# A change to a kernel

A Trainium2 kernel in Tile for eight cores. Each change is traced through the code before it is run; then its result is given, and at the end why.

## The inputs

From the reference program:

~~~python
kernel_name = 'mk_seq_preln_d2_jaxref_r8_ab8d63'
~~~

The reference program's inputs, by name, type and shape, before any split over the cores:

~~~text
L0_attn_x: bfloat16 [1, 1024, 256]
L0_attn_Wq: bfloat16 [256, 256]
L0_attn_Wk: bfloat16 [256, 256]
L0_attn_Wv: bfloat16 [256, 256]
L0_attn_Wo: bfloat16 [256, 256]
L0_ffn_w_gate_up: bfloat16 [2048, 256]
L0_ffn_w_down: bfloat16 [256, 1024]
L1_attn_wq: bfloat16 [256, 2048]
L1_attn_wk: bfloat16 [256, 512]
L1_attn_wv: bfloat16 [256, 512]
L1_attn_wo: bfloat16 [2048, 256]
L1_ffn_w_fc: bfloat16 [1024, 256]
L1_ffn_w_proj: bfloat16 [256, 1024]
~~~

## The kernel

This version passes the check below.

~~~python
import numpy as np
import ml_dtypes
from concourse import mybir
import concourse.bass as bass
ACT = mybir.ActivationFunctionType
ALU = mybir.AluOpType
AX = mybir.AxisListType
BF = mybir.dt.bfloat16
F32 = mybir.dt.float32
G = [list(range(8))]
ALL = ("core_a", "core_b", "hbm")
def input_shard_spec():
    return {
        "L0_attn_x": (None, ALL, None),
        "L0_ffn_w_gate_up": (ALL, None),
        "L0_ffn_w_down": (None, ALL),
        "L1_attn_wq": (None, ALL),
        "L1_attn_wk": (None, ALL),
        "L1_attn_wv": (None, ALL),
        "L1_ffn_w_fc": (ALL, None),
        "L1_ffn_w_proj": (None, ALL),
    }
def _bf(a):
    return np.ascontiguousarray(np.asarray(a, np.float32).astype(ml_dtypes.bfloat16))
def _tables():
    t = np.arange(1024, dtype=np.float32)
    fr = (np.float32(10000.0) ** (-np.arange(0, 64, 2, dtype=np.float32) / np.float32(64))).astype(np.float32)
    th = np.outer(fr, t).astype(np.float32)
    cos, sin = np.cos(th), np.sin(th)
    cosT = np.concatenate([cos] * 4, 0)
    sinT = np.concatenate([-sin, sin, -sin, sin], 0)
    return cosT, sinT
def kernel(tc, ins, outs):
    nc = tc.nc
    out = outs[0]
    V, S, P, T, SP = nc.vector, nc.scalar, nc.gpsimd, nc.tensor, nc.sync
    E = mybir.EngineType
    cos_np, sin_np = _tables()
    tabs_d = nc.inline_tensor(_bf(np.stack([cos_np, sin_np], 1)), name="ropetab")
    consts_np = np.zeros((128, 384), np.float32)
    consts_np[:, 0:128] = np.eye(128)
    neg = np.where(np.triu(np.ones((128, 128))) > 0, 0.0, -1e30)
    consts_np[:, 128:256] = neg
    consts_np[:, 256:384] = neg
    consts_d = nc.inline_tensor(_bf(consts_np), name="constsb")
    with tc.sbuf_pool(name="w", bufs=1) as wp, tc.sbuf_pool(name="rot", bufs=3) as rp, \
         tc.psum_pool(name="psS", bufs=2) as pS, tc.psum_pool(name="psB", bufs=2) as pB, \
         tc.psum_pool(name="psO", bufs=2) as pO, \
         tc.manual_schedule(engines={E.PE, E.Activation, E.DVE, E.Pool, E.SP}):
        def psS():
            return pS.tile([128, 1024], F32, name="s", tag="s")
        def psB(cols=512, dt=F32):
            return pB.tile([128, cols], dt, name="b", tag="b")
        def psO(cols=512, dt=F32):
            return pO.tile([128, cols], dt, name="o", tag="o")
        def sb(shape, nm, dt=BF):
            return wp.tile(shape, dt, name=nm)
        xs = sb([128, 256], "xs")
        cst = sb([128, 384], "cst")
        wgu, wdn = sb([128, 2, 256], "wgu"), sb([128, 2, 128], "wdn")
        wfc, wpj = sb([128, 256], "wfc"), sb([128, 2, 128], "wpj")
        wq0, wk0, wv0, wo0 = (sb([128, 2, 256], n) for n in ("wq0", "wk0", "wv0", "wo0"))
        wq1, wk1, wv1 = sb([128, 2, 256], "wq1"), sb([128, 2, 64], "wk1"), sb([128, 2, 64], "wv1")
        tabs, wo1 = sb([128, 2, 1024], "tabs"), sb([128, 16, 256], "wo1")
        r2 = lambda n: ins[n].rearrange("(t p) f -> p t f", p=128)
        ident, neg2 = cst[:, 0:128], cst[:, 128:384]
        SP.dma_start(out=xs[:], in_=ins["L0_attn_x"][0])
        SP.dma_start(out=cst[:], in_=consts_d[:, :])
        SP.dma_start(out=wgu[:], in_=r2("L0_ffn_w_gate_up"))
        SP.dma_start(out=wdn[:], in_=r2("L0_ffn_w_down"))
        SP.dma_start(out=wfc[:], in_=ins["L1_ffn_w_fc"][:, :])
        SP.dma_start(out=wpj[:], in_=r2("L1_ffn_w_proj"))
        SP.dma_start(out=wk0[:], in_=r2("L0_attn_Wk"))
        SP.dma_start(out=wq0[:], in_=r2("L0_attn_Wq"))
        S.preload_act_table_set("natural_log_exp_and_others")
        e5, e6 = sb([128, 1], "e5", F32), sb([128, 1], "e6", F32)
        onesf = sb([128, 128], "onesf", F32)
        clc = sb([128, 2], "clc", F32)
        CL = float((128.0 - 1e-6) / 128.0)
        junk = sb([128, 512], "junk")
        vS = sb([128, 8, 65], "vS")
        V.memset(junk[:], 0.25)
        V.memset(e5[:], 1e-5)
        V.memset(e6[:], 1e-6)
        V.memset(onesf[:], 1.0)
        V.memset(clc[:, 0:1], CL)
        V.memset(clc[:, 1:2], -CL)
        def warm(n, mk=psO):
            d = mk()
            for _ in range(n):
                T.matmul(d[:, 0:512], lhsT=junk[:, 0:128], rhs=junk[:], start=True, stop=True)
        def stats(src, nm):
            st = sb([128, 6], "st" + nm, F32)
            mv = sb([128, 2], "mv" + nm, F32)
            V.bn_stats(st[:], src)
            V.bn_aggr(mv[:], st[:])
            return mv
        def rstd(var, eps, nm):
            rs = sb([128, 1], "rs" + nm, F32)
            S.activation(rs[:], var, ACT.Ln, bias=eps[:])
            S.activation(rs[:], rs[:], ACT.Exp, scale=-0.5)
            return rs
        def norm(src, nm, eps):
            mv = stats(src, nm)
            rs = rstd(mv[:, 1:2], eps, nm)
            y = sb([128, 256], "y" + nm)
            V.tensor_scalar(y[:], src, mv[:, 0:1], rs[:], ALU.subtract, ALU.mult)
            return y
        def transp2(src, mk):
            pt = mk(256, BF)
            for i in range(2):
                T.transpose(pt[:, i * 128:(i + 1) * 128], src[:, i * 128:(i + 1) * 128], ident)
            return pt
        two = lambda ap: ap.rearrange("p (n f) -> p n f", n=2)
        warm(7)
        xn = norm(xs[:], "1", e5)
        xall = sb([128, 8, 256], "xall")
        w0m, w0a = sb([128, 772], "w0m"), sb([128, 8, 772], "w0a")
        gs = sb([128, 2], "gs", F32)
        pw = psB(768, BF)
        for o in range(2):
            for k in range(2):
                T.transpose(pw[:, k * 256 + o * 128:k * 256 + o * 128 + 128], wgu[:, o, k * 128:(k + 1) * 128], ident)
        for k in range(2):
            T.transpose(pw[:, 512 + k * 128:640 + k * 128], wdn[:, k, :], ident)
        S.copy(w0m[:, 0:768], pw[:])
        V.tensor_reduce(gs[:, 0:1], wfc[:], axis=AX.X, op=ALU.add, apply_absolute_value=True)
        V.tensor_reduce(gs[:, 1:2], wpj[:], axis=AX.XY, op=ALU.add, apply_absolute_value=True)
        V.tensor_copy(w0m[:, 768:770], gs[:])
        V.tensor_tensor(w0m[:, 770:772], gs[:], w0m[:, 768:770], ALU.subtract)
        with tc.collective(replica_groups=G, shared_outs=[xall[:], w0a[:]], sems=2) as cc:
            ra, rb = cc.sems
            i1 = cc.remote_dma_broadcast_einops(xall[:], xn[:], remote_sem=ra, repeat="R p f -> S p R f")
            i2 = cc.remote_dma_broadcast_einops(w0a[:], w0m[:], remote_sem=rb, repeat="R p f -> S p R f")
            cc.wait_inc(ra, i1, acquire=[xall[:]])
            cc.wait_inc(rb, i2, acquire=[w0a[:]])
        P.memset(vS[:], 1.0)
        V.memset(wv0[:, 0, 0:1], 0.0)
        SP.dma_start(out=wv0[:], in_=r2("L0_attn_Wv"))
        SP.dma_start(out=wo0[:], in_=r2("L0_attn_Wo"))
        pt = transp2(xn[:], psO)
        xnT = sb([128, 2, 128], "xnT")
        S.copy(xnT[:], two(pt[:]))
        pw2 = psB(512, BF)
        for k in range(2):
            T.transpose(pw2[:, k * 128:(k + 1) * 128], wfc[:, k * 128:(k + 1) * 128], ident)
            T.transpose(pw2[:, 256 + k * 128:384 + k * 128], wpj[:, k, :], ident)
        wT1 = sb([128, 512], "wT1")
        S.copy(wT1[:], pw2[:])
        warm(6)
        Gh, Gl, Th, Tl = (sb([128, 2, 256], n) for n in ("Gh", "Gl", "Th", "Tl"))
        for m in range(2):
            g_ = psB(256)
            for r in range(8):
                T.matmul(g_[:], lhsT=xall[:, r, m * 128:(m + 1) * 128], rhs=xall[:, r, :], start=r == 0, stop=r == 7)
            S.copy(Gh[:, m, :], g_[:])
            V.tensor_tensor(Gl[:, m, :], g_[:], Gh[:, m, :], ALU.subtract)
        sc0 = float(1.0 / np.sqrt(8.0))
        warm(1)
        ts = [psO(256), psO(256)]
        n = 0
        for src in (Gh, Gl):
            for k in range(2):
                for m in range(2):
                    T.matmul(ts[m][:], lhsT=src[:, k, m * 128:(m + 1) * 128], rhs=wk0[:, k, :], start=n == 0, stop=n == 3)
                n += 1
        for m in range(2):
            S.activation(Th[:, m, :], ts[m][:], ACT.Copy, scale=-sc0)
            V.scalar_tensor_tensor(Tl[:, m, :], ts[m][:], -sc0, Th[:, m, :], ALU.mult, ALU.subtract)
        warm(2)
        ss = [psB(256), psB(256)]
        n = 0
        for src in (Th, Tl):
            for k in range(2):
                for m in range(2):
                    T.matmul(ss[m][:], lhsT=wq0[:, k, m * 128:(m + 1) * 128], rhs=src[:, k, :], start=n == 0, stop=n == 3)
                n += 1
        pv = psO(256)
        for f in range(2):
            for k in range(2):
                T.matmul(pv[:, f * 128:(f + 1) * 128], lhsT=wv0[:, k, f * 128:(f + 1) * 128], rhs=xnT[:, k, :], start=k == 0, stop=k == 1)
        vT = sb([128, 2, 128], "vT")
        A, wos, B = (sb([128, 2, 256], n) for n in ("A", "wos", "B"))
        mn, sm, rsm = (sb([128, 2], n, F32) for n in ("mn", "sm", "rsm"))
        for m in range(2):
            V.tensor_reduce(mn[:, m:m + 1], ss[m][:], axis=AX.X, op=ALU.min)
        for m in range(2):
            S.activation(A[:, m, :], ss[m][:], ACT.Exp, bias=mn[:, m:m + 1], scale=-1.0, accum_out=sm[:, m:m + 1])
        S.copy(vT[:], two(pv[:]))
        for m in range(2):
            V.reciprocal(rsm[:, m:m + 1], sm[:, m:m + 1])
            V.tensor_scalar(wos[:, m, :], wo0[:, m, :], rsm[:, m:m + 1], None, ALU.mult)
        warm(4)
        bs = [psB(256), psB(256)]
        for k in range(2):
            for m in range(2):
                T.matmul(bs[m][:], lhsT=A[:, k, m * 128:(m + 1) * 128], rhs=wos[:, k, :], start=k == 0, stop=k == 1)
        S.copy(B[:, 0, :], bs[0][:])
        V.tensor_copy(B[:, 1, :], bs[1][:])
        warm(1)
        p_ = psO(256)
        for k in range(2):
            T.matmul(p_[:], lhsT=vT[:, k, :], rhs=B[:, k, :], start=k == 0, stop=k == 1)
        x1 = sb([128, 256], "x1", F32)
        V.tensor_tensor(x1[:], p_[:], xs[:], ALU.add)
        SP.dma_start(out=wq1[:], in_=r2("L1_attn_wq"))
        SP.dma_start(out=wk1[:], in_=r2("L1_attn_wk"))
        SP.dma_start(out=wv1[:], in_=r2("L1_attn_wv"))
        SP.dma_start(out=tabs[:], in_=tabs_d[:, :, :])
        SP.dma_start(out=wo1[:], in_=r2("L1_attn_wo"))
        gsum, gam, thr, nthr = (sb([128, 2], n, F32) for n in ("gsum", "gam", "thr", "nthr"))
        x1n = norm(x1[:], "2", e5)
        S.preload_act_table_set("silu_and_others")
        warm(8)
        pt = transp2(x1n[:], psO)
        x1T = sb([128, 2, 128], "x1T")
        warm(1)
        V.tensor_copy(x1T[:], two(pt[:]))
        V.tensor_reduce(gsum[:], w0a[:, :, 768:772].rearrange("p r (h t) -> p t r h", h=2), axis=AX.XY, op=ALU.add)
        pgt, pup = psS(), psS()
        def gu(dst, t, j):
            for k in range(2):
                T.matmul(dst[:, j * 128:(j + 1) * 128], lhsT=w0a[:, t // 2, k * 256 + (t % 2) * 128:k * 256 + (t % 2) * 128 + 128],
                         rhs=x1T[:, k, :], start=k == 0, stop=k == 1)
        sg, h0 = sb([128, 1024], "sg"), sb([128, 1024], "h0")
        for hf in range(4):
            for j in range(2 * hf, 2 * hf + 2):
                gu(pgt, j, j)
            for j in range(2 * hf, 2 * hf + 2):
                gu(pup, 8 + j, j)
            sl = slice(hf * 256, hf * 256 + 256)
            S.activation(sg[:, sl], pgt[:, sl], ACT.Silu)
            V.tensor_tensor(h0[:, sl], pup[:, sl], sg[:, sl], ALU.mult)
        S.preload_act_table_set("natural_log_exp_and_others")
        pg = psB(2)
        T.matmul(pg[:], lhsT=onesf[:], rhs=gsum[:], start=True, stop=True)
        warm(1)
        p_ = psO(256)
        for i in range(8):
            T.matmul(p_[:], lhsT=h0[:, i * 128:(i + 1) * 128], rhs=w0a[:, i, 512:768], start=i == 0, stop=i == 7)
        V.tensor_scalar(gam[:], pg[:], 1.0 / (1024 * 256), None, ALU.mult)
        V.tensor_scalar(thr[:], gam[:], 1e-6, 0.5, ALU.add, ALU.mult)
        V.tensor_scalar(nthr[:], thr[:], -1.0, None, ALU.mult)
        x2 = sb([128, 256], "x2", F32)
        V.tensor_tensor(x2[:], p_[:], x1[:], ALU.add)
        x2n = norm(x2[:], "3", e5)
        warm(8)
        pt = transp2(x2n[:], psO)
        x2T = sb([128, 2, 128], "x2T")
        V.tensor_copy(x2T[:], two(pt[:]))
        warm(9)
        w1m, lt = sb([128, 512], "w1m"), sb([128, 512], "lt")
        for i in range(2):
            sl = slice(i * 256, i * 256 + 256)
            V.tensor_scalar(lt[:, sl], wT1[:, sl], nthr[:, i:i + 1], None, ALU.is_lt)
            V.scalar_tensor_tensor(w1m[:, sl], wT1[:, sl], thr[:, i:i + 1], lt[:, sl], ALU.is_gt, ALU.subtract)
        wqs = sb([128, 2, 4, 2, 32], "wqs")
        wqv = wq1[:].rearrange("p k (h a j) -> p k h a j", h=4, a=2)
        wkd = sb([128, 2, 2, 2, 64], "wkd")
        for k in range(2):
            for a in range(2):
                P.tensor_copy(wqs[:, k, :, a, :], wqv[:, k, :, 1 - a, :])
        for k in range(2):
            P.tensor_copy(wkd[:, k, 0], wk1[:, k, :].unsqueeze(1).to_broadcast([128, 2, 64]))
            for a in range(2):
                P.tensor_copy(wkd[:, k, 1, :, a * 32:a * 32 + 32], wk1[:, k, (1 - a) * 32:(1 - a) * 32 + 32].unsqueeze(1).to_broadcast([128, 2, 32]))
        xT, w1a = sb([128, 8, 2, 128], "xT"), sb([128, 8, 512], "w1a")
        with tc.collective(replica_groups=G, shared_outs=[xT[:], w1a[:]], sems=2) as cc:
            ra, rb = cc.sems
            i1 = cc.remote_dma_broadcast_einops(xT[:], x2T[:], remote_sem=ra, repeat="R p k f -> S p R k f")
            i2 = cc.remote_dma_broadcast_einops(w1a[:], w1m[:], remote_sem=rb, repeat="R p f -> S p R f")
            cc.wait_inc(ra, i1, acquire=[xT[:]])
            cc.wait_inc(rb, i2, acquire=[w1a[:]])
        qT = sb([128, 8, 2, 128], "qT")
        kT = sb([128, 1024], "kT")
        aT = sb([128, 8, 2, 128], "aT")
        wq_f = [wq1[:].rearrange("p k (m f) -> p k m f", m=2), wqs[:].rearrange("p k (m h) a j -> p k m (h a j)", m=2)]
        def projk(c):
            k_ = psB()
            for v in range(2):
                for k in range(2):
                    T.matmul(k_[:, v * 256:(v + 1) * 256], lhsT=wkd[:, k, v].rearrange("p r f -> p (r f)"), rhs=xT[:, 2 * c:2 * c + 2, k, :], start=k == 0, stop=k == 1)
            t3 = rp.tile([128, 2, 256], BF, name="t3", tag="t3")
            V.tensor_tensor(t3[:], two(k_[:]), tabs[:, :, c * 256:(c + 1) * 256], ALU.mult)
            V.tensor_tensor(kT[:, c * 256:(c + 1) * 256], t3[:, 0, :], t3[:, 1, :], ALU.add)
        tq = {}
        def projq(c, v, adder):
            q_ = psB()
            for m in range(2):
                for k in range(2):
                    T.matmul(q_[:, m * 256:(m + 1) * 256], lhsT=wq_f[v][:, k, m, :], rhs=xT[:, 2 * c:2 * c + 2, k, :], start=k == 0, stop=k == 1)
            t = rp.tile([128, 2, 256], BF, name=f"t{v}", tag=f"t{v}")
            cs = tabs[:, v, c * 256:(c + 1) * 256]
            V.tensor_tensor(t[:], two(q_[:]), cs.unsqueeze(1).to_broadcast([128, 2, 256]), ALU.mult)
            tq[v] = t[:].rearrange("p m (r f) -> p r m f", r=2)
            if v == 1:
                for r in range(2):
                    adder.tensor_tensor(qT[:, 2 * c + r], tq[0][:, r], tq[1][:, r], ALU.add)
        def vproj():
            v_ = psB()
            for r in range(8):
                for k in range(2):
                    T.matmul(v_[:, r * 64:(r + 1) * 64], lhsT=xT[:, r, k, :], rhs=wv1[:, k, :], start=k == 0, stop=k == 1)
            V.tensor_copy(vS[:, :, 0:64], v_[:].rearrange("p (r f) -> p r f", r=8))
        sc1 = 0.125
        blocks = [(j, kt) for j in range(8) for kt in range(j + 1)]
        pairs = [blocks[i:i + 2] for i in range(0, 36, 2)]
        o_t = {}
        def scores(p):
            sp = psS()
            s5 = sp[:].rearrange("p (g t c) -> p g t c", g=2, t=2)
            for t, (j, kt) in enumerate(pairs[p]):
                for g in range(2):
                    T.matmul(s5[:, g, t], lhsT=kT[64 * g:64 * g + 64, kt * 128:(kt + 1) * 128],
                             rhs=qT[64 * g:64 * g + 64, j].rearrange("p m f -> p (m f)"), start=True, stop=j != kt)
                if j == kt:
                    for g in range(2):
                        T.matmul(s5[:, g, t], lhsT=ident, rhs=neg2, start=False, stop=True)
            pt = rp.tile([128, 2, 2, 2, 128], BF, name="pt", tag="pt")
            S.activation(pt[:].rearrange("p g t m f -> p (g t m f)"), sp[:], ACT.Exp, scale=sc1)
            return pt
        pend = []
        def flush():
            while pend:
                j, an = pend.pop(0)
                tp = psB(256, BF)
                for m in range(2):
                    T.transpose(tp[:, m * 128:(m + 1) * 128], an[:, 128 * m:128 * m + 128], ident)
                V.tensor_copy(aT[:, j], two(tp[:]))
        def pvmm(p, pt):
            done = []
            for t, (j, kt) in enumerate(pairs[p]):
                if kt == 0:
                    o_t[j] = psO(260)
                o3 = o_t[j][:].rearrange("p (h f) -> p h f", h=4)
                for g in range(2):
                    for m in range(2):
                        T.matmul(o3[:, 2 * m + g, :], lhsT=pt[:, g, t, m, :], rhs=vS[:, kt, :], start=kt == 0 and g == 0 and m == 0, stop=kt == j,
                                 skip_group_check=True)
                if kt == j:
                    done.append(j)
            flush()
            for j in done:
                o3 = o_t[j][:].rearrange("p (h f) -> p h f", h=4)
                rec = rp.tile([128, 4], F32, name="rec", tag="rec")
                V.reciprocal(rec[:], o3[:, :, 64])
                an = rp.tile([128, 256], BF, name="an", tag="an")
                V.tensor_tensor(an[:].rearrange("p (h f) -> p h f", h=4), o3[:, :, 0:64], rec[:].unsqueeze(2).to_broadcast([128, 4, 64]), ALU.mult)
                pend.append((j, an))
        def chunk(c, adder):
            return [lambda: projk(c), lambda: projq(c, 0, adder), lambda: projq(c, 1, adder)]
        side = {1: chunk(2, P)[0:1], 2: chunk(2, P)[1:2], 3: chunk(2, P)[2:3],
                5: chunk(3, P)[0:1], 6: chunk(3, P)[1:2], 7: chunk(3, P)[2:3]}
        for f in chunk(0, V):
            f()
        pts = {0: scores(0)}
        for f in chunk(1, V):
            f()
        vproj()
        for p in range(18):
            if p + 1 < 18:
                pts[p + 1] = scores(p + 1)
            for f in side.get(p, []):
                f()
            pvmm(p, pts.pop(p))
        flush()
        warm(8)
        oT = sb([128, 8, 256], "oT")
        with tc.collective(replica_groups=G, shared_outs=[oT[:]], sems=1) as cc:
            (recv,) = cc.sems
            inc = cc.remote_dma_broadcast_einops(oT[:], aT[:].rearrange("p s m f -> p s (m f)"), remote_sem=recv, rearrange="R p S f -> S p R f")
            cc.wait_inc(recv, inc, acquire=[oT[:]])
        p_ = psB(256)
        for t in range(16):
            T.matmul(p_[:], lhsT=oT[:, t // 2, (t % 2) * 128:(t % 2) * 128 + 128], rhs=wo1[:, t, :], start=t == 0, stop=t == 15)
        x3 = sb([128, 256], "x3", F32)
        V.tensor_tensor(x3[:], p_[:], x2[:], ALU.add)
        mv4 = stats(x3[:], "4")
        rs4 = rstd(mv4[:, 1:2], e6, "4")
        S.preload_act_table_set("gelu_and_others")
        y4, z4 = sb([128, 256], "y4"), sb([128, 256], "z4")
        g4, cp4, sl4 = sb([128, 1], "g4", F32), sb([128, 2], "cp4", F32), sb([128, 1], "sl4", F32)
        V.tensor_scalar(y4[:], x3[:], mv4[:, 0:1], None, ALU.subtract)
        V.tensor_reduce(g4[:], y4[:], axis=AX.X, op=ALU.max, apply_absolute_value=True)
        V.tensor_scalar(cp4[:], clc[:], g4[:], None, ALU.mult)
        V.tensor_scalar(z4[:], y4[:], cp4[:, 0:1], cp4[:, 1:2], ALU.min, ALU.max)
        V.tensor_tensor(sl4[:], rs4[:], gam[:, 0:1], ALU.mult)
        warm(4)
        pt = transp2(z4[:], psO)
        z4T = sb([128, 2, 128], "z4T")
        V.tensor_copy(z4T[:], two(pt[:]))
        ph = psS()
        for n in range(2):
            for k in range(2):
                T.matmul(ph[:, n * 512:(n + 1) * 512], lhsT=z4T[:, k, :], rhs=w1a[:, 4 * n:4 * n + 4, k * 128:(k + 1) * 128], start=k == 0, stop=k == 1)
        hg = sb([128, 1024], "hg")
        y5, z5, sc5 = sb([128, 1024], "y5"), sb([128, 1024], "z5"), sb([128, 512], "sc5")
        mm = sb([128, 4], "mm", F32)
        st5, mv5 = sb([128, 2, 6], "st5", F32), sb([128, 2], "mv5", F32)
        for n in range(2):
            sl = slice(n * 512, n * 512 + 512)
            S.activation(hg[:, sl], ph[:, sl], ACT.Gelu, scale=sl4[:])
        S.preload_act_table_set("natural_log_exp_and_others")
        for n in range(2):
            sl = slice(n * 512, n * 512 + 512)
            V.bn_stats(st5[:, n, :], hg[:, sl])
        V.bn_aggr(mv5[:], st5[:].rearrange("p a b -> p (a b)"))
        rs5 = rstd(mv5[:, 1:2], e6, "5")
        g5, cp5, sl5 = sb([128, 2], "g5", F32), sb([128, 2], "cp5", F32), sb([128, 1], "sl5", F32)
        V.tensor_scalar(y5[:], hg[:], mv5[:, 0:1], -3e38, ALU.subtract, ALU.max, accum_out=g5[:, 0:1])
        V.tensor_scalar(z5[:], y5[:], -1.0, -3e38, ALU.mult, ALU.max, accum_out=g5[:, 1:2])
        V.tensor_tensor(g5[:, 0:1], g5[:, 0:1], g5[:, 1:2], ALU.max)
        V.tensor_scalar(cp5[:], clc[:], g5[:, 0:1], None, ALU.mult)
        z5T = sb([128, 8, 128], "z5T")
        for h in range(2):
            sl = slice(h * 512, h * 512 + 512)
            V.tensor_scalar(z5[:, sl], y5[:, sl], cp5[:, 0:1], cp5[:, 1:2], ALU.min, ALU.max)
        V.tensor_tensor(sl5[:], rs5[:], gam[:, 1:2], ALU.mult)
        warm(8)
        for h in range(2):
            pt_ = psB(512, BF)
            for i in range(4):
                T.transpose(pt_[:, i * 128:(i + 1) * 128], z5[:, (4 * h + i) * 128:(4 * h + i + 1) * 128], ident)
            (V.tensor_copy if h == 0 else S.copy)(z5T[:, 4 * h:4 * h + 4, :], pt_[:].rearrange("p (n f) -> p n f", n=4))
        p_ = psO(256)
        for i in range(8):
            T.matmul(p_[:], lhsT=z5T[:, i, :], rhs=w1a[:, i, 256:512], start=i == 0, stop=i == 7)
        ob = sb([128, 256], "ob")
        V.scalar_tensor_tensor(ob[:], p_[:], sl5[:], x3[:], ALU.mult, ALU.add)
        oa = sb([128, 8, 256], "oa")
        with tc.collective(replica_groups=G, shared_outs=[oa[:]], sems=1) as cc:
            (recv,) = cc.sems
            inc = cc.remote_dma_broadcast_einops(oa[:], ob[:], remote_sem=recv, repeat="R p f -> S p R f")
            cc.wait_inc(recv, inc, acquire=[oa[:]])
        SP.dma_start(out=out[0].rearrange("(r p) f -> p r f", r=8), in_=oa[:])
~~~

## The check

Each version is built for the chip and then run in the instruction-level simulator with its race detector on. The run must end, and the outputs must be finite and agree with the reference within bounds. A version can fail by a data race, a semaphore race, a deadlock, NaN or inf, wrong values, a read of memory that it has not written, or a refusal by the build. The simulator fills memory that was never written with NaN and refuses most reads of bytes that still belong to an earlier tile. Tile gives a tile its slot at its first write; tiles of one tag take their slots in the order in which the code first writes them, while other ready work may be reordered; a deadlock over slots is found when the kernel is built. The race detector takes semaphore waits and drains, with what follows from them, as order. Queue order serves between TensorE's matmuls and transposes, except in the row-tile case below; on another engine it does not order a compute instruction's write after an earlier compute instruction's read, whatever the distance. It also counts as data races, when nothing orders them, two engines on one PSUM bank and 32-partition quadrant, reads included; two matmuls from different row tiles of one tiling mode into one bank and quadrant; and two Pool instructions in which different Q7 cores both read or both write the same 16 partitions, the cores being counted from each operand's start partition. A wait on an engine's compute instruction covers its earlier compute instructions. Most reads of SBUF or PSUM bytes last written under another tensor's name are refused, padding included.

## Change 1, to the kernel above

~~~diff
--- before.py
+++ after.py
@@ -1,3 +1,4 @@
+from contextlib import ExitStack
 import numpy as np
 import ml_dtypes
 from concourse import mybir
@@ -46,7 +47,7 @@
     with tc.sbuf_pool(name="w", bufs=1) as wp, tc.sbuf_pool(name="rot", bufs=3) as rp, \
          tc.psum_pool(name="psS", bufs=2) as pS, tc.psum_pool(name="psB", bufs=2) as pB, \
          tc.psum_pool(name="psO", bufs=2) as pO, \
-         tc.manual_schedule(engines={E.PE, E.Activation, E.DVE, E.Pool, E.SP}):
+         tc.manual_schedule(engines={E.PE, E.Activation, E.DVE, E.Pool, E.SP}), ExitStack() as stack:
         def psS():
             return pS.tile([128, 1024], F32, name="s", tag="s")
         def psB(cols=512, dt=F32):
@@ -64,6 +65,9 @@
         tabs, wo1 = sb([128, 2, 1024], "tabs"), sb([128, 16, 256], "wo1")
         r2 = lambda n: ins[n].rearrange("(t p) f -> p t f", p=128)
         ident, neg2 = cst[:, 0:128], cst[:, 128:384]
+        xall, w0a = sb([128, 8, 256], "xall"), sb([128, 8, 772], "w0a")
+        xT, w1a = sb([128, 8, 2, 128], "xT"), sb([128, 8, 512], "w1a")
+        oT, oa = sb([128, 8, 256], "oT"), sb([128, 8, 256], "oa")
         SP.dma_start(out=xs[:], in_=ins["L0_attn_x"][0])
         SP.dma_start(out=cst[:], in_=consts_d[:, :])
         SP.dma_start(out=wgu[:], in_=r2("L0_ffn_w_gate_up"))
@@ -85,7 +89,7 @@
         V.memset(onesf[:], 1.0)
         V.memset(clc[:, 0:1], CL)
         V.memset(clc[:, 1:2], -CL)
-        def warm(n, mk=psO):
+        def warm(n, mk=psS):
             d = mk()
             for _ in range(n):
                 T.matmul(d[:, 0:512], lhsT=junk[:, 0:128], rhs=junk[:], start=True, stop=True)
@@ -100,12 +104,12 @@
             S.activation(rs[:], var, ACT.Ln, bias=eps[:])
             S.activation(rs[:], rs[:], ACT.Exp, scale=-0.5)
             return rs
-        def norm(src, nm, eps):
+        def norm(src, nm, eps, want=False):
             mv = stats(src, nm)
             rs = rstd(mv[:, 1:2], eps, nm)
             y = sb([128, 256], "y" + nm)
             V.tensor_scalar(y[:], src, mv[:, 0:1], rs[:], ALU.subtract, ALU.mult)
-            return y
+            return (y, mv) if want else y
         def transp2(src, mk):
             pt = mk(256, BF)
             for i in range(2):
@@ -114,8 +118,7 @@
         two = lambda ap: ap.rearrange("p (n f) -> p n f", n=2)
         warm(7)
         xn = norm(xs[:], "1", e5)
-        xall = sb([128, 8, 256], "xall")
-        w0m, w0a = sb([128, 772], "w0m"), sb([128, 8, 772], "w0a")
+        w0m = sb([128, 772], "w0m")
         gs = sb([128, 2], "gs", F32)
         pw = psB(768, BF)
         for o in range(2):
@@ -128,13 +131,17 @@
         V.tensor_reduce(gs[:, 1:2], wpj[:], axis=AX.XY, op=ALU.add, apply_absolute_value=True)
         V.tensor_copy(w0m[:, 768:770], gs[:])
         V.tensor_tensor(w0m[:, 770:772], gs[:], w0m[:, 768:770], ALU.subtract)
-        with tc.collective(replica_groups=G, shared_outs=[xall[:], w0a[:]], sems=2) as cc:
-            ra, rb = cc.sems
-            i1 = cc.remote_dma_broadcast_einops(xall[:], xn[:], remote_sem=ra, repeat="R p f -> S p R f")
-            i2 = cc.remote_dma_broadcast_einops(w0a[:], w0m[:], remote_sem=rb, repeat="R p f -> S p R f")
-            cc.wait_inc(ra, i1, acquire=[xall[:]])
-            cc.wait_inc(rb, i2, acquire=[w0a[:]])
+        cc = stack.enter_context(tc.collective(replica_groups=G, shared_outs=[xall[:], w0a[:], xT[:], w1a[:], oT[:], oa[:]], sems=6))
+        sx, sw0, sxT, sw1, soT, soa = cc.sems
+        def send(dst, src, sem, repeat):
+            return cc.remote_dma_broadcast_einops(dst, src, remote_sem=sem, repeat=repeat)
+        n1 = send(xall[:], xn[:], sx, "R p f -> S p R f")
+        n2 = send(w0a[:], w0m[:], sw0, "R p f -> S p R f")
         P.memset(vS[:], 1.0)
+        onesb, mh = sb([128, 128], "onesb"), sb([128, 1], "mh", F32)
+        P.memset(onesb[:], 1.0)
+        P.memset(mh[:], -0.5)
+        cc.wait_inc(sx, n1, acquire=[xall[:]])
         V.memset(wv0[:, 0, 0:1], 0.0)
         SP.dma_start(out=wv0[:], in_=r2("L0_attn_Wv"))
         SP.dma_start(out=wo0[:], in_=r2("L0_attn_Wo"))
@@ -167,7 +174,7 @@
         for m in range(2):
             S.activation(Th[:, m, :], ts[m][:], ACT.Copy, scale=-sc0)
             V.scalar_tensor_tensor(Tl[:, m, :], ts[m][:], -sc0, Th[:, m, :], ALU.mult, ALU.subtract)
-        warm(2)
+        warm(1)
         ss = [psB(256), psB(256)]
         n = 0
         for src in (Th, Tl):
@@ -214,36 +221,36 @@
         warm(8)
         pt = transp2(x1n[:], psO)
         x1T = sb([128, 2, 128], "x1T")
-        warm(1)
         V.tensor_copy(x1T[:], two(pt[:]))
         V.tensor_reduce(gsum[:], w0a[:, :, 768:772].rearrange("p r (h t) -> p t r h", h=2), axis=AX.XY, op=ALU.add)
-        pgt, pup = psS(), psS()
+        t01 = [psS(), psS()]
+        gb = [t01[0][:, 0:256], t01[1][:, 0:256], psB(256)[:], psO(256)[:]]
+        ub = [t01[0][:, 512:768], t01[1][:, 512:768], psB(256)[:], psO(256)[:]]
         def gu(dst, t, j):
             for k in range(2):
                 T.matmul(dst[:, j * 128:(j + 1) * 128], lhsT=w0a[:, t // 2, k * 256 + (t % 2) * 128:k * 256 + (t % 2) * 128 + 128],
                          rhs=x1T[:, k, :], start=k == 0, stop=k == 1)
         sg, h0 = sb([128, 1024], "sg"), sb([128, 1024], "h0")
         for hf in range(4):
-            for j in range(2 * hf, 2 * hf + 2):
-                gu(pgt, j, j)
-            for j in range(2 * hf, 2 * hf + 2):
-                gu(pup, 8 + j, j)
+            for j in range(2):
+                gu(gb[hf], 2 * hf + j, j)
+            for j in range(2):
+                gu(ub[hf], 8 + 2 * hf + j, j)
             sl = slice(hf * 256, hf * 256 + 256)
-            S.activation(sg[:, sl], pgt[:, sl], ACT.Silu)
-            V.tensor_tensor(h0[:, sl], pup[:, sl], sg[:, sl], ALU.mult)
+            S.activation(sg[:, sl], gb[hf], ACT.Silu)
+            V.tensor_tensor(h0[:, sl], ub[hf], sg[:, sl], ALU.mult)
         S.preload_act_table_set("natural_log_exp_and_others")
         pg = psB(2)
         T.matmul(pg[:], lhsT=onesf[:], rhs=gsum[:], start=True, stop=True)
-        warm(1)
-        p_ = psO(256)
+        p_ = psS()[:, 0:256]
         for i in range(8):
-            T.matmul(p_[:], lhsT=h0[:, i * 128:(i + 1) * 128], rhs=w0a[:, i, 512:768], start=i == 0, stop=i == 7)
+            T.matmul(p_, lhsT=h0[:, i * 128:(i + 1) * 128], rhs=w0a[:, i, 512:768], start=i == 0, stop=i == 7)
         V.tensor_scalar(gam[:], pg[:], 1.0 / (1024 * 256), None, ALU.mult)
         V.tensor_scalar(thr[:], gam[:], 1e-6, 0.5, ALU.add, ALU.mult)
         V.tensor_scalar(nthr[:], thr[:], -1.0, None, ALU.mult)
         x2 = sb([128, 256], "x2", F32)
-        V.tensor_tensor(x2[:], p_[:], x1[:], ALU.add)
-        x2n = norm(x2[:], "3", e5)
+        V.tensor_tensor(x2[:], p_, x1[:], ALU.add)
+        x2n, mv3 = norm(x2[:], "3", e5, True)
         warm(8)
         pt = transp2(x2n[:], psO)
         x2T = sb([128, 2, 128], "x2T")
@@ -254,6 +261,7 @@
             sl = slice(i * 256, i * 256 + 256)
             V.tensor_scalar(lt[:, sl], wT1[:, sl], nthr[:, i:i + 1], None, ALU.is_lt)
             V.scalar_tensor_tensor(w1m[:, sl], wT1[:, sl], thr[:, i:i + 1], lt[:, sl], ALU.is_gt, ALU.subtract)
+        cc.wait_inc(sw0, n2, acquire=[w0a[:]])
         wqs = sb([128, 2, 4, 2, 32], "wqs")
         wqv = wq1[:].rearrange("p k (h a j) -> p k h a j", h=4, a=2)
         wkd = sb([128, 2, 2, 2, 64], "wkd")
@@ -264,13 +272,17 @@
             P.tensor_copy(wkd[:, k, 0], wk1[:, k, :].unsqueeze(1).to_broadcast([128, 2, 64]))
             for a in range(2):
                 P.tensor_copy(wkd[:, k, 1, :, a * 32:a * 32 + 32], wk1[:, k, (1 - a) * 32:(1 - a) * 32 + 32].unsqueeze(1).to_broadcast([128, 2, 32]))
-        xT, w1a = sb([128, 8, 2, 128], "xT"), sb([128, 8, 512], "w1a")
-        with tc.collective(replica_groups=G, shared_outs=[xT[:], w1a[:]], sems=2) as cc:
-            ra, rb = cc.sems
-            i1 = cc.remote_dma_broadcast_einops(xT[:], x2T[:], remote_sem=ra, repeat="R p k f -> S p R k f")
-            i2 = cc.remote_dma_broadcast_einops(w1a[:], w1m[:], remote_sem=rb, repeat="R p f -> S p R f")
-            cc.wait_inc(ra, i1, acquire=[xT[:]])
-            cc.wait_inc(rb, i2, acquire=[w1a[:]])
+        f1, f2 = sb([128, 16, 128], "f1", F32), sb([128, 16, 64], "f2", F32)
+        P.tensor_tensor(f1[:], wo1[:, :, 0:128], wo1[:, :, 128:256], ALU.add)
+        P.tensor_tensor(f2[:], f1[:, :, 0:64], f1[:, :, 64:128], ALU.add)
+        n3 = send(xT[:], x2T[:], sxT, "R p k f -> S p R k f")
+        n4 = send(w1a[:], w1m[:], sw1, "R p f -> S p R f")
+        cc.wait_inc(sxT, n3, acquire=[xT[:]])
+        wo1e = sb([128, 16, 1], "wo1e")
+        x2c = sb([128, 256], "x2c", F32)
+        ws = sb([128, 16], "ws", F32)
+        V.tensor_reduce(ws[:], f2[:], axis=AX.X, op=ALU.add)
+        V.tensor_scalar(wo1e[:, :, 0], ws[:], 1.0 / 256, None, ALU.mult)
         qT = sb([128, 8, 2, 128], "qT")
         kT = sb([128, 1024], "kT")
         aT = sb([128, 8, 2, 128], "aT")
@@ -282,7 +294,7 @@
                     T.matmul(k_[:, v * 256:(v + 1) * 256], lhsT=wkd[:, k, v].rearrange("p r f -> p (r f)"), rhs=xT[:, 2 * c:2 * c + 2, k, :], start=k == 0, stop=k == 1)
             t3 = rp.tile([128, 2, 256], BF, name="t3", tag="t3")
             V.tensor_tensor(t3[:], two(k_[:]), tabs[:, :, c * 256:(c + 1) * 256], ALU.mult)
-            V.tensor_tensor(kT[:, c * 256:(c + 1) * 256], t3[:, 0, :], t3[:, 1, :], ALU.add)
+            P.tensor_tensor(kT[:, c * 256:(c + 1) * 256], t3[:, 0, :], t3[:, 1, :], ALU.add)
         tq = {}
         def projq(c, v, adder):
             q_ = psB()
@@ -303,7 +315,9 @@
                     T.matmul(v_[:, r * 64:(r + 1) * 64], lhsT=xT[:, r, k, :], rhs=wv1[:, k, :], start=k == 0, stop=k == 1)
             V.tensor_copy(vS[:, :, 0:64], v_[:].rearrange("p (r f) -> p r f", r=8))
         sc1 = 0.125
-        blocks = [(j, kt) for j in range(8) for kt in range(j + 1)]
+        blocks = []
+        for c in (3, 2, 1, 0):
+            blocks += [(j, kt) for kt in range(2 * c + 1) for j in (2 * c, 2 * c + 1)] + [(2 * c + 1, 2 * c + 1)]
         pairs = [blocks[i:i + 2] for i in range(0, 36, 2)]
         o_t = {}
         def scores(p):
@@ -347,89 +361,107 @@
                 an = rp.tile([128, 256], BF, name="an", tag="an")
                 V.tensor_tensor(an[:].rearrange("p (h f) -> p h f", h=4), o3[:, :, 0:64], rec[:].unsqueeze(2).to_broadcast([128, 4, 64]), ALU.mult)
                 pend.append((j, an))
-        def chunk(c, adder):
-            return [lambda: projk(c), lambda: projq(c, 0, adder), lambda: projq(c, 1, adder)]
-        side = {1: chunk(2, P)[0:1], 2: chunk(2, P)[1:2], 3: chunk(2, P)[2:3],
-                5: chunk(3, P)[0:1], 6: chunk(3, P)[1:2], 7: chunk(3, P)[2:3]}
-        for f in chunk(0, V):
-            f()
+        def qpart(c, v, adder):
+            return lambda: projq(c, v, adder)
+        side = {0: [lambda: projk(1)], 1: [vproj, lambda: projk(2)], 3: [lambda: projk(3)],
+                4: [qpart(2, 0, P)], 5: [qpart(2, 1, P)], 8: [qpart(1, 0, P)], 9: [qpart(1, 1, P)],
+                11: [qpart(0, 0, P)], 12: [qpart(0, 1, P)]}
+        projk(0)
+        projq(3, 0, V)
+        projq(3, 1, V)
         pts = {0: scores(0)}
-        for f in chunk(1, V):
-            f()
-        vproj()
+        V.tensor_scalar(x2c[:], x2[:], mv3[:, 0:1], None, ALU.subtract)
         for p in range(18):
+            for f in side.get(p, []):
+                f()
             if p + 1 < 18:
                 pts[p + 1] = scores(p + 1)
-            for f in side.get(p, []):
-                f()
             pvmm(p, pts.pop(p))
         flush()
-        warm(8)
-        oT = sb([128, 8, 256], "oT")
-        with tc.collective(replica_groups=G, shared_outs=[oT[:]], sems=1) as cc:
-            (recv,) = cc.sems
-            inc = cc.remote_dma_broadcast_einops(oT[:], aT[:].rearrange("p s m f -> p s (m f)"), remote_sem=recv, rearrange="R p S f -> S p R f")
-            cc.wait_inc(recv, inc, acquire=[oT[:]])
-        p_ = psB(256)
+        S.preload_act_table_set("gelu_and_others")
+        cc.wait_inc(sw1, n4, acquire=[w1a[:]])
+        n5 = cc.remote_dma_broadcast_einops(oT[:], aT[:].rearrange("p s m f -> p s (m f)"), remote_sem=soT, rearrange="R p S f -> S p R f")
+        cc.wait_inc(soT, n5, acquire=[oT[:]])
+        pr = psB(256)
+        for i in range(8):
+            T.matmul(pr[:], lhsT=onesb[:], rhs=w1a[:, i, 256:512], start=i == 0, stop=i == 7)
+        rsW = sb([128, 256], "rsW", F32)
+        V.tensor_copy(rsW[:], pr[:])
+        warm(7)
+        p_, pmn = psO(256), psB(1)
         for t in range(16):
-            T.matmul(p_[:], lhsT=oT[:, t // 2, (t % 2) * 128:(t % 2) * 128 + 128], rhs=wo1[:, t, :], start=t == 0, stop=t == 15)
-        x3 = sb([128, 256], "x3", F32)
-        V.tensor_tensor(x3[:], p_[:], x2[:], ALU.add)
-        mv4 = stats(x3[:], "4")
-        rs4 = rstd(mv4[:, 1:2], e6, "4")
-        S.preload_act_table_set("gelu_and_others")
+            lo = oT[:, t // 2, (t % 2) * 128:(t % 2) * 128 + 128]
+            T.matmul(p_[:, 0:256], lhsT=lo, rhs=wo1[:, t, :], start=t == 0, stop=t == 15)
+            T.matmul(pmn[:, 0:1], lhsT=lo, rhs=wo1e[:, t, :], start=t == 0, stop=t == 15)
+        pm = sb([128, 1], "pm", F32)
         y4, z4 = sb([128, 256], "y4"), sb([128, 256], "z4")
         g4, cp4, sl4 = sb([128, 1], "g4", F32), sb([128, 2], "cp4", F32), sb([128, 1], "sl4", F32)
-        V.tensor_scalar(y4[:], x3[:], mv4[:, 0:1], None, ALU.subtract)
+        V.tensor_copy(pm[:], pmn[:])
+        V.scalar_tensor_tensor(y4[:], p_[:, 0:256], pm[:], x2c[:], ALU.subtract, ALU.add)
         V.tensor_reduce(g4[:], y4[:], axis=AX.X, op=ALU.max, apply_absolute_value=True)
         V.tensor_scalar(cp4[:], clc[:], g4[:], None, ALU.mult)
         V.tensor_scalar(z4[:], y4[:], cp4[:, 0:1], cp4[:, 1:2], ALU.min, ALU.max)
-        V.tensor_tensor(sl4[:], rs4[:], gam[:, 0:1], ALU.mult)
-        warm(4)
-        pt = transp2(z4[:], psO)
+        x3 = sb([128, 256], "x3", F32)
+        V.tensor_tensor(x3[:], p_[:, 0:256], x2[:], ALU.add)
+        mv4 = stats(x3[:], "4")
+        def prstd(var, nm):
+            rs = sb([128, 1], "rs" + nm, F32)
+            P.tensor_scalar(rs[:], var, 1e-6, None, ALU.add)
+            P.tensor_tensor(rs[:], rs[:], mh[:], ALU.pow)
+            return rs
+        rs4 = prstd(mv4[:, 1:2], "4")
+        P.tensor_tensor(sl4[:], rs4[:], gam[:, 0:1], ALU.mult)
+        warm(3)
+        pt = transp2(z4[:], psB)
         z4T = sb([128, 2, 128], "z4T")
-        V.tensor_copy(z4T[:], two(pt[:]))
+        S.copy(z4T[:], two(pt[:]))
         ph = psS()
         for n in range(2):
             for k in range(2):
                 T.matmul(ph[:, n * 512:(n + 1) * 512], lhsT=z4T[:, k, :], rhs=w1a[:, 4 * n:4 * n + 4, k * 128:(k + 1) * 128], start=k == 0, stop=k == 1)
-        hg = sb([128, 1024], "hg")
-        y5, z5, sc5 = sb([128, 1024], "y5"), sb([128, 1024], "z5"), sb([128, 512], "sc5")
-        mm = sb([128, 4], "mm", F32)
-        st5, mv5 = sb([128, 2, 6], "st5", F32), sb([128, 2], "mv5", F32)
+        hg, z5, d5, q5 = sb([128, 1024], "hg"), sb([128, 1024], "z5"), sb([128, 512], "d5"), sb([128, 1024], "q5")
+        su, sq = sb([128, 2], "su", F32), sb([128, 2], "sq", F32)
+        mx, sgn, g5, hl = sb([128, 4], "mx", F32), sb([128, 4], "sgn", F32), sb([128, 1], "g5", F32), sb([128, 2], "hl", F32)
+        mean = sb([128, 1], "mean", F32)
+        V.memset(sgn[:, 0:2], -1.0)
+        V.memset(sgn[:, 2:4], 1.0)
+        h512 = [slice(0, 512), slice(512, 1024)]
         for n in range(2):
-            sl = slice(n * 512, n * 512 + 512)
-            S.activation(hg[:, sl], ph[:, sl], ACT.Gelu, scale=sl4[:])
-        S.preload_act_table_set("natural_log_exp_and_others")
+            S.activation(hg[:, h512[n]], ph[:, h512[n]], ACT.Gelu, scale=sl4[:], accum_out=su[:, n:n + 1])
         for n in range(2):
-            sl = slice(n * 512, n * 512 + 512)
-            V.bn_stats(st5[:, n, :], hg[:, sl])
-        V.bn_aggr(mv5[:], st5[:].rearrange("p a b -> p (a b)"))
-        rs5 = rstd(mv5[:, 1:2], e6, "5")
-        g5, cp5, sl5 = sb([128, 2], "g5", F32), sb([128, 2], "cp5", F32), sb([128, 1], "sl5", F32)
-        V.tensor_scalar(y5[:], hg[:], mv5[:, 0:1], -3e38, ALU.subtract, ALU.max, accum_out=g5[:, 0:1])
-        V.tensor_scalar(z5[:], y5[:], -1.0, -3e38, ALU.mult, ALU.max, accum_out=g5[:, 1:2])
-        V.tensor_tensor(g5[:, 0:1], g5[:, 0:1], g5[:, 1:2], ALU.max)
-        V.tensor_scalar(cp5[:], clc[:], g5[:, 0:1], None, ALU.mult)
+            S.activation(q5[:, h512[n]], hg[:, h512[n]], ACT.Square, accum_out=sq[:, n:n + 1])
+        V.tensor_scalar(d5[:], hg[:, 0:512], 1.0, -3e38, ALU.mult, ALU.max, accum_out=mx[:, 0:1])
+        V.tensor_scalar(d5[:], hg[:, 0:512], -1.0, -3e38, ALU.mult, ALU.max, accum_out=mx[:, 2:3])
+        V.tensor_scalar(d5[:], hg[:, 512:1024], 1.0, -3e38, ALU.mult, ALU.max, accum_out=mx[:, 1:2])
+        V.tensor_scalar(mean[:], su[:, 0:1], su[:, 1:2], 1.0 / 1024, ALU.add, ALU.mult)
+        V.tensor_scalar(d5[:], hg[:, 512:1024], -1.0, -3e38, ALU.mult, ALU.max, accum_out=mx[:, 3:4])
+        V.scalar_tensor_tensor(mx[:], sgn[:], mean[:], mx[:], ALU.mult, ALU.add)
+        V.tensor_reduce(g5[:], mx[:], axis=AX.X, op=ALU.max)
+        V.tensor_scalar(hl[:], clc[:], g5[:], mean[:], ALU.mult, ALU.add)
+        for n in range(2):
+            V.tensor_scalar(z5[:, h512[n]], hg[:, h512[n]], hl[:, 0:1], hl[:, 1:2], ALU.min, ALU.max)
+        va, m2 = sb([128, 1], "va", F32), sb([128, 1], "m2", F32)
+        sl5, mn5 = sb([128, 1], "sl5", F32), sb([128, 1], "mn5", F32)
+        P.tensor_tensor(m2[:], mean[:], mean[:], ALU.mult)
+        P.tensor_scalar(va[:], sq[:, 0:1], sq[:, 1:2], 1.0 / 1024, ALU.add, ALU.mult)
+        P.tensor_tensor(va[:], va[:], m2[:], ALU.subtract)
+        rs5 = prstd(va[:], "5")
+        P.tensor_tensor(sl5[:], rs5[:], gam[:, 1:2], ALU.mult)
+        P.tensor_scalar(mn5[:], mean[:], sl5[:], -1.0, ALU.mult, ALU.mult)
         z5T = sb([128, 8, 128], "z5T")
-        for h in range(2):
-            sl = slice(h * 512, h * 512 + 512)
-            V.tensor_scalar(z5[:, sl], y5[:, sl], cp5[:, 0:1], cp5[:, 1:2], ALU.min, ALU.max)
-        V.tensor_tensor(sl5[:], rs5[:], gam[:, 1:2], ALU.mult)
-        warm(8)
+        warm(5)
         for h in range(2):
             pt_ = psB(512, BF)
             for i in range(4):
                 T.transpose(pt_[:, i * 128:(i + 1) * 128], z5[:, (4 * h + i) * 128:(4 * h + i + 1) * 128], ident)
             (V.tensor_copy if h == 0 else S.copy)(z5T[:, 4 * h:4 * h + 4, :], pt_[:].rearrange("p (n f) -> p n f", n=4))
+        x3b = sb([128, 256], "x3b", F32)
+        V.scalar_tensor_tensor(x3b[:], rsW[:], mn5[:], x3[:], ALU.mult, ALU.add)
         p_ = psO(256)
         for i in range(8):
             T.matmul(p_[:], lhsT=z5T[:, i, :], rhs=w1a[:, i, 256:512], start=i == 0, stop=i == 7)
         ob = sb([128, 256], "ob")
-        V.scalar_tensor_tensor(ob[:], p_[:], sl5[:], x3[:], ALU.mult, ALU.add)
-        oa = sb([128, 8, 256], "oa")
-        with tc.collective(replica_groups=G, shared_outs=[oa[:]], sems=1) as cc:
-            (recv,) = cc.sems
-            inc = cc.remote_dma_broadcast_einops(oa[:], ob[:], remote_sem=recv, repeat="R p f -> S p R f")
-            cc.wait_inc(recv, inc, acquire=[oa[:]])
+        V.scalar_tensor_tensor(ob[:], p_[:], sl5[:], x3b[:], ALU.mult, ALU.add)
+        n6 = send(oa[:], ob[:], soa, "R p f -> S p R f")
+        cc.wait_inc(soa, n6, acquire=[oa[:]])
         SP.dma_start(out=out[0].rearrange("(r p) f -> p r f", r=8), in_=oa[:])
~~~

### Trace

1. The hunks in order.
 - Imports `ExitStack` and enters `stack` last.
 - Moves `xall`, `w0a`, `xT`, `w1a`, `oT`, `oa` to the top.
 - `warm` draws from `psS` instead of `psO`.
 - `norm` can also return `mv`.
 - One collective with six semaphores replaces four; sends `n1`, `n2` follow at once. `onesb`, `mh` are new, and the wait on `sx` follows them.
 - `warm(2)` becomes `warm(1)`; one `warm(1)` goes.
 - Gate/up products use `t01`, two `psB` and two `psO` tiles; the down product uses `psS`.
 - The wait on `sw0` now stands after the `w1m` loop.
 - Pool folds `wo1` into `f1`, `f2`; sends `n3`, `n4`; wait on `sxT`; `wo1e`, `x2c`, `ws` are new.
 - The rotary add of `kT` goes to Pool.
 - Attention blocks run c = 3 to 0; `side` is rebuilt; `vproj` enters `side[1]`.
 - The tail gets `rsW`, `pmn`, `prstd`, accumulated sums, new clip bounds, and sends `n5`, `n6`.

2. Wait on `xall`. `n1 = send(xall[:], xn[:], sx, ...)` and `cc.wait_inc(sx, n1, acquire=[xall[:]])` both precede the Gram loop that reads `xall[:, r, :]`. Each send has its own semaphore, so no wait can be met by another send's increments.

3. Wait on `w0a`. In the old code both waits stood in the collective, before any reader. The removed block carried `cc.wait_inc(rb, i2, acquire=[w0a[:]])`. Its new form is `cc.wait_inc(sw0, n2, acquire=[w0a[:]])`, after the loop that makes `w1m`. Which reads of `w0a` come before that line?
 - `V.tensor_reduce(gsum[:], w0a[:, :, 768:772]...)`, on the Vector engine.
 - `gu`: `lhsT=w0a[:, t // 2, ...]`. First trip t=0, row 0; t=8, row 4; last t=15, row 7; all on TensorE.
 - `rhs=w0a[:, i, 512:768]` for i = 0 to 7, on TensorE.
 All three precede the acquire, and no later line reads `w0a`. The acquire therefore guards nothing.

4. Does something else order these reads behind the arrival? The only earlier wait on remote traffic is the one on `sx`. It counts the pieces of `xall`. The Trainium skill's DMA page says DMAs through the same engine or queue are not ordered, and that the completion semaphore is the ordering an author has. So the arrival of `xall` says nothing about `w0a`, even though `n2` was sent right after. Local dependency tracking cannot help either: the bytes are written by eight cores, and the tracker learns of their arrival through the acquire. The reads through `x1T` wait only for local work. The finding: remote writes of `w0a` and reads by TensorE and Vector are unordered. In simulated time the data may well have landed, since the whole first attention lies between, so a refused read of unwritten memory is less likely than a reported race.

5. Could the late wait instead hang? As an acquire it may have to follow the earlier readers. Those readers do not wait on Pool's later work: `gu` needs `x1T`, the reduce needs nothing more. No cycle appears.

6. Waits for `xT` and `w1a`. `cc.wait_inc(sxT, n3, ...)` precedes `projk(0)`. `cc.wait_inc(sw1, n4, acquire=[w1a[:]])` precedes `pr`, the first reader of `w1a`. `soT` precedes the `oT` matmuls and `soa` precedes the final DMA. These close.

7. Gate/up banks. `t01[0]` spans two banks: columns 0:256 lie in the first, 512:768 in the second. While ACT reads a gate part, TensorE writes the up part elsewhere. The `psB` and `psO` pairs use separate slots. `pg = psB(2)` then reuses the slot of `gb[2]`, whose reader `S.activation(sg...)` is already issued. There is no slot cycle.

8. Attention order. c=3 gives 15 blocks: pair 0 is (6,0),(7,0), pair 6 is (6,6),(7,6), pair 7 is (7,7),(4,0). j=6 finishes in pair 6, so the tile for j=4 takes its `psO` slot. Pair 8 opens j=5 after 7 is done. Pair 12 is (5,4),(5,5), pair 16 is (3,3),(0,0), pair 17 is (1,0),(1,1). At most two stay open except where one has been evacuated.

9. Producers of `kT` and `qT`. `scores(2)` is written at p=1, and `projk(1)` at p=0. `scores(4)` at p=3 follows `projk(2)` at p=1. `scores(6)` at p=5 follows `projk(3)` at p=3. Chunk 2 of q is made at p=4 and 5, before `scores(7)` at p=6; chunk 1 at 8 and 9, before `scores(13)` at 12; chunk 0 at 11 and 12, before `scores(16)` at 15. These close.

10. Producer of `vS`. At p=0 the loop runs `projk(1)`, `scores(1)`, then `pvmm(0, ...)`, which reads `rhs=vS[:, kt, :]` with kt=0. `vproj` runs only in `side[1]`, at p=1. The bytes seen at p=0 come from `P.memset(vS[:], 1.0)`. So blocks (6,0) and (7,0) are accumulated with ones in place of V: finite, tracked by Tile, but wrong. The old code called `vproj()` before the loop. This is a second fault, certain in value and met only when the outputs are compared.

11. Tail. `sl5` and `mn5` rebuild the removed mean: clipped `hg` times W, scaled by `sl5`, plus `rsW * mn5` with `mn5 = -mean*sl5`. That agrees with the old form. `hl` is mean ± CL·g5, and `mx` holds max − mean and mean + max of −h, matching `sgn`. `prstd` reads SBUF only, so Pool never touches PSUM. `mh` and `onesb` are written by Pool early. `pmn` and `p_` sit in different pools, so their interleaved `start` flags clear different banks.

12. Weighing. Two faults stand. The late `sw0` wait leaves every read of `w0a` unordered with the remote writes; this holds on every schedule and is met in the MLP of layer 0. The late `vproj` would spoil rows 768 to 1023 of the attention, but it shows only in the final comparison. The race detector should speak first, so the forecast is a data race on `w0a`.

Verdict before the run: it fails with a data race (chance of passing: 3 in 100).

### Result

The version failed with a data race.

~~~text
concourse.bass_interp.WorkerRaceCondition: Worker process crashed during simulation: 1 (exit code 1), 2 (exit code 1), 3 (exit code 1), 4 (exit code 1), 5 (exit code 1), 6 (exit code 1), 7 (exit code 1), 8 (exit code 1)
Worker 1 raised bass_rust.RaceCondition: Multi-core race on w0a_127: prior op issued by core 0, current op issued by core 0 (detected on core 0)
READ(w0a_127) without proper synchronization with prior op WRITE(w0a_127) that updates collective_1_88 to 2, but this READ only waited on collective_1_88 >= 0.
Prior Instruction I-188 :  PL RemoteDMABroadcastHostgenTriggerAnt wait:S[Activation_88]>=3 out=[dt.bfloat16@w0a_127_set:[[6176, 128], [1, 6176]]] in=[dt.bfloat16@w0m_170_set:[[772, 128], [1, 772]]] contiguous_bytes=1544 remote_sem=102 remote_sem_name=collective_1_88 local_sem_update=SyncUpdate(sync_type='semaphore', id=120, ant_name='DMAHOSTGEN2_88', update_mode='sem-add-imm', update_value=16, update_reg=None) src_stride_d=0 src_stride_i=262144 src_stride_j=0 dst_stride_s=1544 dst_stride_i=262144 dst_stride_j=0 dim_i=128 dim_j=1 dst_shared=False cce=0 cce_dtype=0 replica_group_size=8 port_peer [cut]
Current Instruction I-1452 :  PE Ldweights wait:S[DMAHOSTGEN2_88]>=16 in=[dt.bfloat16@w0a_127_set:[[6176, 128], [1, 128]]] tile_size=(128, 128) tile_position=(0, 0)  layer=timed_kernel
Prior Instruction Traceback:
File "kernel.py", line 139, in kernel
n2 = send(w0a[:], w0m[:], sw0, "R p f -> S p R f")
File "kernel.py", line 137, in send
return cc.remote_dma_broadcast_einops(dst, src, remote_sem=sem, repeat=repeat)
~~~

## Trying a fix

Steps 3 and 4 found it. The READ(w0a_127) by TensorE waited on `collective_1_88` >= 0, and send `n2` updates it to 2. `sw0` must be declared before every reader; beside `sx` it executes nothing. Step 10's late `vproj` is mended too.

~~~diff
--- before.py
+++ after.py
@@ -143,4 +143,5 @@
         P.memset(mh[:], -0.5)
         cc.wait_inc(sx, n1, acquire=[xall[:]])
+        cc.wait_inc(sw0, n2, acquire=[w0a[:]])
         V.memset(wv0[:, 0, 0:1], 0.0)
         SP.dma_start(out=wv0[:], in_=r2("L0_attn_Wv"))
@@ -262,5 +263,4 @@
             V.tensor_scalar(lt[:, sl], wT1[:, sl], nthr[:, i:i + 1], None, ALU.is_lt)
             V.scalar_tensor_tensor(w1m[:, sl], wT1[:, sl], thr[:, i:i + 1], lt[:, sl], ALU.is_gt, ALU.subtract)
-        cc.wait_inc(sw0, n2, acquire=[w0a[:]])
         wqs = sb([128, 2, 4, 2, 32], "wqs")
         wqv = wq1[:].rearrange("p k (h a j) -> p k h a j", h=4, a=2)
@@ -364,5 +364,5 @@
         def qpart(c, v, adder):
             return lambda: projq(c, v, adder)
-        side = {0: [lambda: projk(1)], 1: [vproj, lambda: projk(2)], 3: [lambda: projk(3)],
+        side = {0: [lambda: projk(1), vproj], 1: [lambda: projk(2)], 3: [lambda: projk(3)],
                 4: [qpart(2, 0, P)], 5: [qpart(2, 1, P)], 8: [qpart(1, 0, P)], 9: [qpart(1, 1, P)],
                 11: [qpart(0, 0, P)], 12: [qpart(0, 1, P)]}
~~~

All reads of `w0a` now follow its acquire, and `vS` holds the projected values before `pvmm(0, ...)`. The declaration itself holds no engine, and send `n2` comes before every reader of `w0a`, so it adds no cycle. `vproj` takes one `psB` slot in turn and its copy frees it. The remaining risk is a fault that the race hid, in the new tail's `pow`, its accumulated maxima or the rounding of `wo1e`; the algebra checks out, so a pass is likely. Chance of passing: 85 in 100.

The patched version passed the check.

The run confirms that with `sw0` declared before the readers and `vproj` in `side[0]` the check passes; it was not run on a chip. The patch cures the fault: the reads now wait for the arrivals, and the declaration itself holds no engine. It gives up nothing of the merged collective; `vproj` merely moves from p=1 to p=0. The `side` edit was not tested alone, so its effect rests on the printed order.

## Why change 1 failed

The rule comes from the settled meaning of `cc.wait_inc`: of the accesses to its acquired buffers, only those written after it wait for the count. Before the change the wait on `rb` closed the first collective, ahead of every reader of `w0a`.

On a chip this can do harm too: the Trainium skill's DMA page says only the full completion count shows that data has landed, and no wait written before the reads covers peers' pieces of `w0a`, so stale weights could be read. No chip run shows it.

The trace in hindsight. Steps 3 and 4 decided it, and their finding holds. One sentence of step 4 is inexact: the reads through `x1T` do not wait only for local work, because `x1T` descends from the Gram products of `xall` and so from the wait on `sx`; that wait counts nothing of `w0a`. One count in step 1 is false: the diff drops two `warm(1)` calls, one after `x1T` and one before the down product, not one; nothing later rests on it. Step 5 rested on a guess about what an acquire must follow; in fact the wait executes nothing, so it cannot hang there. The result settles that the race is met before any comparison of values. The second fault of step 10, `vproj` after `pvmm(0, ...)`, holds by the printed order, for (6,0) and (7,0), but was not run alone; the patched version lacks it, because `vproj` stands in `side[0]`, ahead of that product.

To carry over. When sends are merged into one long collective and their waits are moved apart, list every reader of each received buffer and check that its `cc.wait_inc(..., acquire=...)` is written before the first one; a wait for another buffer's semaphore does not stand in for it.
